# A change to a kernel

A Trainium2 kernel in raw Bass. Each change is traced through the code before it is run; then its result is given, and at the end why.

## The inputs

From the reference program:

~~~python
kernel_name = 'mk_xattn_ffn_d1_seqx_r4_246e97'
~~~

The reference program's inputs, by name, type and shape:

~~~text
x: float32 [2, 1024, 256]
ctx_1024: float32 [2, 77, 256]
L0_xattn_Wq: float32 [256, 256]
L0_xattn_bq: float32 [256]
L0_xattn_Wk: float32 [256, 256]
L0_xattn_bk: float32 [256]
L0_ffn_Wr: float32 [256, 8]
L0_ffn_W1: float32 [8, 256, 1024]
L0_ffn_b1: float32 [8, 1024]
L0_ffn_W2: float32 [8, 1024, 256]
L0_ffn_b2: float32 [8, 256]
~~~

## The kernel

This version passes the check below. Parts that the changes do not touch are left out, as marked.

~~~python
from contextlib import ExitStack
import concourse.bass as bass
from concourse import mybir
ALU = mybir.AluOpType
ACT = mybir.ActivationFunctionType
AXX = mybir.AxisListType.X
F32 = mybir.dt.float32
F16 = mybir.dt.float16
I32 = mybir.dt.int32
P = 128
D = 256
KD = D // P
B, S = 2, 1024
CTX = 77
E, F = 8, 1024
FC = F // P
TOKENS = B * S
TILES = TOKENS // P
TPB = S // P
GT = 4
GROUPS = TILES // GT
SLOTS = (TOKENS + E * (P - 1)) // P
MIN_SLOTS = TOKENS // P
ST = SLOTS + 1
ROW = D + 4
MEAN, RSTD, PMAX = D, D + 1, D + 2
EPS = 1e-5
ATT_SCALE = 1.0 / 32.0
XS = 64.0
WS = 64.0
HS = 16.0
WE = 2 * KD * F
PIECE = 1024
PIECES = E * 4
RING = 6
LATE_RING = 4
FAR = 8192.0
def build(nc, x, ctx, wq, bq, wk, bk, wr, w1, b1, w2, b2, out):
    assert SLOTS >= E and (TOKENS + 1) < FAR
    with ExitStack() as stack:
        def sb(name, shape, dt=F32):
            return stack.enter_context(nc.sbuf_tensor(name, shape, dt))
        def sem(name):
            return stack.enter_context(nc.semaphore(name))
        scratch = nc.dram_tensor("token_rows", [TOKENS + 1, ROW], F32, kind="Internal").ap()
        w1_pair = sb("w1_pair", [P, E * WE], F16)
        w2_pair = sb("w2_pair", [P, E * WE], F16)
        stage = sb("stage", [P, LATE_RING, PIECE])
        b2_rep = sb("b2_rep", [P, E * D])
        b1_T = sb("b1_T", [P, E * FC])
        gathered = sb("gathered", [P, SLOTS * ROW])
        xT = [gathered[:, g * 1024:(g + 1) * 1024].rearrange("p (k n) -> p k n", k=KD) for g in range(GROUPS)]
        probs = gathered[:, 4096:4096 + GT * 80].rearrange("p (j c) -> p j c", j=GT)
        wq_sb = gathered[:, 4416:4928].rearrange("p (k d) -> p k d", k=KD)
# ... lines 55 to 67 left out
        before = sb("before", [P, P], F16)
# ... lines 69 to 107 left out
        place = gathered[:, 4224:4352]
        more = sb("more", [P, E, TILES - 1])
        extra = sb("extra", [P, E])
        last = sb("last", [P, E])
        base = sb("base", [P, E])
        pos = sb("pos", [P, TILES], I32)
        pos_row = sb("pos_row", [P, TILES], I32)
        pos_rowf = sb("pos_rowf", [P, TILES])
        pos_slot = sb("pos_slot", [P, TILES], I32)
        slot_eq = gathered[:, 0:TILES * ST // 2].bitcast(F16).rearrange("p (t s) -> p t s", t=TILES)
        done_e = sb("done_e", [1, ST, E])
        slot_ef = sb("slot_ef", [1, ST])
        slot_w = sb("slot_w", [1, ST], I32)
        slot_b1 = sb("slot_b1", [1, ST], I32)
        slot_b2 = sb("slot_b2", [1, ST], I32)
        empty = sb("empty", [P, ST])
        from_row = sb("from_row", [P, ST], I32)
        to_row = sb("to_row", [P, ST], I32)
        out_sb = [probsT[:, i * D:(i + 1) * D] for i in range(2)]
        y_sb = sb("y_sb", [P, D])
        psum = stack.enter_context(nc.psum_tensor("psum", [P, 8, 512], F32))
        bank = [psum[:, i, :] for i in range(8)]
# ... lines 130 to 134 left out
        ps_total = bank[3][:, 256:384]
        ps_inv = bank[3][:, 384:384 + ST]
        ps_h = [[bank[0], bank[1]], [bank[2], bank[3]]]
        ps_x = [bank[4][:, 0:D], bank[6][:, 0:D]]
        ps_y = [bank[5], bank[7]]
        ctx_in, wk_in, wq_in, small_in, b1_in, b2_in = (sem(n) for n in (
            "ctx_in", "wk_in", "wq_in", "small_in", "b1_in", "b2_in"))
        x_in = [sem(f"x_in{g}") for g in range(GROUPS)]
        piece_in = [sem(f"piece_in{r}") for r in range(RING)]
        rows_out = [sem(f"rows_out{b}") for b in range(B)]
# ... lines 145 to 160 left out
        slot_ready, onehot_ready, onehot_by_pool, inv_ready, index_ready, table_ready = (sem(n) for n in (
            "slot_ready", "onehot_ready", "onehot_by_pool", "inv_ready", "index_ready", "table_ready"))
# ... lines 163 to 174 left out
        def place_of(i):
            if i >= EARLY_PIECES:
                return (i - EARLY_PIECES) % LATE_RING
            if i in POOL_PIECES:
                return LATE_RING + POOL_PIECES.index(i) % (RING - LATE_RING)
            return sum(n not in POOL_PIECES for n in range(i)) % LATE_RING
        def before_in_place(i):
            return max((n for n in range(i) if place_of(n) == place_of(i)), default=None)
        def piece_views(i):
# ... lines 184 to 187 left out
            if kind < 2:
                src = w1[e, kind * P:(kind + 1) * P, :]
                at = e * WE + kind * F
                return src, place, w1_pair[:, at:at + F], w1_pair[:, at + KD * F:at + (KD + 1) * F]
            half = (kind - 2) * (F // 2)
            src = w2[e, half:half + F // 2, :].rearrange("(c p) d -> p c d", p=P)
            at = e * WE + (kind - 2) * 2 * PIECE
            pair = w2_pair[:, at:at + 2 * PIECE].rearrange("p (c t d) -> p c t d", t=2, d=D)
            return src, place.rearrange("p (c d) -> p c d", d=D), pair[:, :, 0, :], pair[:, :, 1, :]
        def wait_split(engine, i):
            if i in POOL_PIECES:
                engine.wait_ge(lo_by_pool, POOL_PIECES.index(i) + 1)
            else:
                engine.wait_ge(lo_by_dve, sum(n not in POOL_PIECES for n in range(i + 1)))
        def wait_lo(engine, i):
            by_pool = sum(1 for n in range(i + 1) if n in POOL_PIECES)
            if by_pool:
                engine.wait_ge(lo_by_pool, by_pool)
            if i + 1 - by_pool:
                engine.wait_ge(lo_by_dve, i + 1 - by_pool)
        STATS = [("x", g) for g in range(GROUPS)] + [("x1", g) for g in range(GROUPS)]
        seq_of = {key: n for n, key in enumerate(STATS)}
        block = stack.enter_context(nc.Block())
        def slot_offsets(table, engine, width):
            _, values = nc.values_load_multi_w_load_instructions(
                table[0:1, 0:ST], engines=[engine], min_val=0, max_val=(E - 1) * width,
                skip_runtime_bounds_check_because="the table is clamped to the last expert where it is written")
            return values[:SLOTS], values[SLOTS]
        def steps_in_use(engine, in_use, step, last_step):
            def from_step(s):
                if s + 1 == SLOTS:
                    last_step(s)
                    return
                with engine.If(in_use > s + 1):
                    step(s)
                    from_step(s + 1)
                with engine.Else():
                    last_step(s)
            for s in range(MIN_SLOTS - 1):
                step(s)
            from_step(MIN_SLOTS - 1)
        @block.sync
        def _(sp):
            def load_x(g):
                b, i = divmod(g, TPB // GT)
                sp.dma_start(rows[:, g * GT:(g + 1) * GT, 0:D], x_v[b, i]).then_inc(x_in[g], 16)
            sp.dma_start(wk_sb, wk.rearrange("(k p) d -> p k d", p=P)).then_inc(wk_in, 16)
            sp.dma_start(ctx_sb[:, :, 0:D], ctx.rearrange("b c d -> c b d")).then_inc(ctx_in, 16)
            sp.dma_start(wq_sb, wq.rearrange("(k p) d -> p k d", p=P)).then_inc(wq_in, 16)
            load_x(0)
            sp.dma_start(wr_sb[:, :, :], wr.rearrange("(k p) e -> p k e", p=P)).then_inc(small_in, 16)
            with nc.allow_non_contiguous_dma(reason="two bias vectors of 256 elements"):
                sp.dma_start(bk_sb[:, :], bk.rearrange("(k p) -> p k", p=P)).then_inc(small_in, 16)
                sp.dma_start(bq_sb[:, :], bq.rearrange("(k p) -> p k", p=P)).then_inc(small_in, 16)
            sp.dma_start(b1_sb, b1.rearrange("e (c p) -> (e c) p", p=P)).then_inc(b1_in, 16)
            def load_piece(i):
                if before_in_place(i) is not None:
                    wait_split(sp, before_in_place(i))
                src, dst, _, _ = piece_views(i)
                sp.dma_start(dst, src).then_inc(piece_in[place_of(i)], 16)
            def store_rows(b):
                sp.wait_ge(rows_ready, b + 1)
                sp.dma_start(rows_v[b], rows[:, b * TPB:(b + 1) * TPB, :]).then_inc(rows_out[b], 16)
            def relay(s):
                sp.wait_ge(got[s % AHEAD], 16 * (s // AHEAD + 1))
                sp.sem_inc(landed, 1)
            for i in range(EARLY_PIECES + LATE_RING):
                load_piece(i)
                if i in LOAD_X_AFTER:
                    load_x(1 + LOAD_X_AFTER.index(i))
                if i == RING:
                    sp.wait_ge(filled, 1)
                    sp.dma_start(scratch[0:1, :], zero_row[:, :]).then_inc(zero_out, 16)
            store_rows(0)
            wait_lo(sp, EARLY_PIECES - 1)
            sp.dma_start(b2_rep[:, :], b2.rearrange("e d -> (e d)").partition_broadcast(P)).then_inc(b2_in, 16)
            store_rows(1)
            for s in range(SLOTS):
                relay(s)
                if AHEAD - 1 <= s < AHEAD - 1 + LATE_PIECES - LATE_RING:
                    load_piece(EARLY_PIECES + LATE_RING + s - (AHEAD - 1))
        @block.gpsimd
        def _(pool):
            pool.memset(zero_row[:, :], 0.0)
            pool.memset(ident[:, :], 0.0)
            pool.memset(before[:, :], 1.0)
            pool.memset(not_first[:, :], 1.0)
            pool.memset(ones16[:, :], 1.0)
            pool.memset(neg_mean, -1.0 / D)
            pool.memset(ones8[:, :], 1.0)
            pool.memset(neg_half[:, :], -0.5).then_inc(filled, 1)
            pool.wait_ge(filled, 1)
            pool.affine_select(out=ident[:, :], in_=ident[:, :], pattern=[[-1, P]], compare_op=ALU.not_equal,
                               fill=1.0, base=0, channel_multiplier=1).then_inc(consts, 1)
            pool.affine_select(out=before[:, :], in_=before[:, :], pattern=[[1, P]], compare_op=ALU.is_gt,
                               fill=0.0, base=0, channel_multiplier=-1)
            nf = not_first[:, :].rearrange("p (e t) -> p e t", e=E)
            pool.affine_select(out=nf, in_=nf, pattern=[[0, E], [1, TILES]], compare_op=ALU.is_gt,
                               fill=0.0, base=0, channel_multiplier=0)
            pool.iota(iota_r[:, :], pattern=[[1, P]], base=0, channel_multiplier=0,
                      allow_small_or_imprecise_dtypes=True)
            pool.iota(iota_s[:, :], pattern=[[1, ST]], base=0, channel_multiplier=0)
            pool.iota(token1[:, :].rearrange("p (b j) -> p b j", b=B), pattern=[[S, B], [1, TPB]], base=1,
                      channel_multiplier=TPB, allow_small_or_imprecise_dtypes=True)
            pool.iota(rev[:, :], pattern=[[-1, E]], base=E, channel_multiplier=0,
                      allow_small_or_imprecise_dtypes=True)
            pool.iota(steps128[:, :], pattern=[[P, TILES - 1]], base=P, channel_multiplier=0,
                      allow_small_or_imprecise_dtypes=True).then_inc(consts, 1)
            pieces = list(POOL_PIECES)
            def split(n):
                for _ in range(min(n, len(pieces))):
                    i = pieces.pop(0)
                    _, st, hi, lo = piece_views(i)
                    pool.wait_ge(piece_hi, i + 1)
                    pool.tensor_tensor(lo, st, hi, ALU.subtract).then_inc(lo_by_pool, 1)
            for n, (_, g) in enumerate(STATS):
                pool.wait_ge(var_ready, n + 1)
                pool.tensor_tensor(rows[:, g * GT:(g + 1) * GT, RSTD], rows[:, g * GT:(g + 1) * GT, RSTD],
                                   neg_half[:, :], ALU.pow).then_inc(rstd_ready, 1)
                split(SPLIT_POOL[n])
            def gather(s):
                pool.indirect_dma_start(
                    out=gathered[:, s * ROW:(s + 1) * ROW], out_offset=None, in_=scratch[:, :],
                    in_offset=bass.IndirectOffsetOnAxis(ap=from_row[:, s:s + 1], axis=0),
                    bounds_check=TOKENS, oob_is_err=False).then_inc(got[s % AHEAD], 16)
            pool.wait_ge(slot_ready, 1)
            for t in range(DVE_ONEHOTS, TILES):
                pool.tensor_scalar(row_onehot[:, t, :], iota_r[:, :], pos_rowf[:, t:t + 1], token1[:, t:t + 1],
                                   ALU.is_equal, ALU.mult).then_inc(onehot_by_pool, 1)
            pool.wait_ge(index_ready, 2)
            pool.wait_ge(zero_out, 16)
            for b in range(B):
                pool.wait_ge(rows_out[b], 16)
            for s in range(AHEAD):
                gather(s)
            pool.wait_ge(table_ready, 1)
            _, (in_use,) = nc.values_load_multi_w_load_instructions(
                slot_b1[0:1, SLOTS:ST], engines=[mybir.EngineType.Pool], min_val=MIN_SLOTS, max_val=SLOTS,
                skip_runtime_bounds_check_because="the number of slots is bounded by the shapes")
            def scatter(s):
                pool.wait_ge(out_ready, s + 1)
                pool.indirect_dma_start(
                    out=out_rows, out_offset=bass.IndirectOffsetOnAxis(ap=to_row[:, s:s + 1], axis=0),
                    in_=out_sb[s % 2], in_offset=None,
                    bounds_check=TOKENS - 1, oob_is_err=False).then_inc(stored[s % 2], 16)
            def step(s):
                for n in range(AHEAD + 2 * s, AHEAD + 2 * s + 2):
                    if n < SLOTS:
                        pool.wait_ge(got[n % AHEAD], 16 * (n // AHEAD))
                        gather(n)
                if s % 2 == 0:
                    split(1)
                scatter(s)
            def last_step(s):
                scatter(s)
                for q in range(2):
                    pool.wait_ge(stored[q], 16 * ((s + 2 - q) // 2))
            steps_in_use(pool, in_use, step, last_step)
        @block.scalar
        def _(act):
            def copy_xT(g):
                act.wait_ge(xT_ready, g + 1)
                for k in range(KD):
                    ins = nc.scalar.copy(xT[g][:, k, :], ps_xT[k][:, :])
                ins.then_inc(xT_copied, 1)
            def split_hi(i):
                _, st, hi, _ = piece_views(i)
                act.wait_ge(piece_in[place_of(i)], 16 * sum(place_of(n) == place_of(i) for n in range(i + 1)))
                if i in POOL_PIECES:
                    nc.scalar.activation(st, st, ACT.Copy, scale=WS).then_inc(piece_scaled, 1)
                    act.wait_ge(piece_scaled, POOL_PIECES.index(i) + 1)
                    nc.scalar.activation(hi, st, ACT.Copy).then_inc(piece_hi, 1)
                else:
                    nc.scalar.activation(hi, st, ACT.Copy, scale=WS).then_inc(piece_hi, 1)
            todo = list(range(EARLY_PIECES))
            def split(n):
                for _ in range(min(n, len(todo))):
                    split_hi(todo.pop(0))
            act.wait_ge(setup_T, 1)
            nc.scalar.copy(wkT[:, 0, :], bank[0][:, 0:D])
            nc.scalar.copy(wkT[:, 1, :], bank[1][:, 0:D])
            for b in range(B):
                nc.scalar.copy(ctxT[:, :, b * CTX:(b + 1) * CTX],
                               bank[2][:, b * 2 * CTX:(b + 1) * 2 * CTX].rearrange("p (k c) -> p k c", k=KD))
            act.wait_ge(setup_T, 2)
            nc.scalar.copy(b1_T[:, :], bank[3][:, 0:E * FC]).then_inc(setup_TC, 1)
            act.wait_ge(setup_k, 1)
            act.wait_ge(small_in, 48)
            for k in range(KD):
                ins = nc.scalar.activation(kT[:, k, :], bank[5][:, k * B * CTX:(k + 1) * B * CTX], ACT.Identity,
                                           bias=bk_sb[:, k:k + 1])
            ins.then_inc(setup_kC, 1)
            copy_xT(0)
            split(SPLIT_ACT[0])
            act.wait_ge(setup_q, 1)
            for k in range(KD):
                nc.scalar.copy(qkT[:, k, :, 0:CTX], bank[7][:, k * B * CTX:(k + 1) * B * CTX]
                               .rearrange("p (b c) -> p b c", b=B))
            nc.scalar.copy(qbias[:, :], bank[6][:, 0:B * CTX]).then_inc(setup_qC, 1)
            act.wait_ge(ctx_wr_ready, 1)
            nc.scalar.copy(ctx_sb[:, :, D:D + E], bank[5][0:CTX, 0:B * E].rearrange("c (b e) -> c b e", e=E)
                           ).then_inc(ctx_wr_copied, 1)
            def exps(g):
                act.wait_ge(nbias_ready, g + 1)
                if g:
                    act.wait_ge(pT_ready, g)
                for j in range(GT):
                    ins = nc.scalar.activation(probs[:, j, 0:CTX], scaled[:, j, :], ACT.Exp,
                                               bias=nbias[:, j:j + 1], scale=ATT_SCALE,
                                               accum_out=ssum[:, g * GT + j:g * GT + j + 1])
                ins.then_inc(exp_ready, 1)
            def copy_pT(g):
                act.wait_ge(pT_ready, g + 1)
                if g:
                    act.wait_ge(att_ready, g)
                nc.scalar.copy(probsT[0:CTX, :], ps_pT[0:CTX, :]).then_inc(pT_copied, 1)
            def logit_exp(b):
                act.wait_ge(ldiff_ready, b + 1)
                nc.scalar.activation(lexp[:, :, :], lscaled[:, :, :], ACT.Exp).then_inc(lexp_ready, 1)
            split(SPLIT_ACT[1])
            for g in range(GROUPS):
                exps(g)
                if g + 1 < GROUPS:
                    copy_xT(g + 1)
                split(SPLIT_ACT[2])
                copy_pT(g)
                split(SPLIT_ACT[3])
                if g == 2:
                    logit_exp(0)
            split(len(todo))
            todo = list(range(EARLY_PIECES, PIECES))
            logit_exp(1)
            def x_high(s):
                q = s % 2
                act.wait_ge(fT_ready, s + 1)
                if s >= 2:
                    act.wait_ge(mm1_ready, 2 * s - 2)
                nc.scalar.activation(x_hi[q], ps_x[q], ACT.Copy, scale=XS).then_inc(xhi_ready, 1)
            def gelus(s, half):
                q = s % 2
                act.wait_ge(mm1_ready, 2 * s + half + 1)
                if s >= 1:
                    act.wait_ge(hlo_ready, 2 * s - 1 + half)
                for c in range(half * 4, half * 4 + 4):
                    ins = nc.scalar.activation(h[:, c * P:(c + 1) * P], ps_h[q][half][:, (c % 4) * P:(c % 4 + 1) * P],
                                               ACT.Gelu, bias=b1_T[:, bass.ds(b1_at[s] + c, 1)],
                                               scale=1.0 / (XS * WS))
                ins.then_inc(gelu_ready, 1)
            act.wait_ge(chosen_ready, 2)
            nc.scalar.activation(nbias[:, 0:1], nbias[:, 1:2], ACT.Gelu)
            act.wait_ge(table_ready, 1)
            b1_at, in_use = slot_offsets(slot_b1, mybir.EngineType.Activation, FC)
            x_high(0)
            x_high(1)
            gelus(0, 0)
            def step(s):
                gelus(s, 1)
                if s + 2 < SLOTS:
                    x_high(s + 2)
                gelus(s + 1, 0)
                split(2 - s % 2)
            steps_in_use(act, in_use, step, lambda s: gelus(s, 1))
        @block.tensor
        def _(pe):
            def mm(o, lhsT, rhs, start, stop):
                return nc.tensor.matmul(o, lhsT, rhs, start=start, stop=stop)
            def transposes(g):
                pe.wait_ge(x_in[g], 16)
                if g:
                    pe.wait_ge(xT_copied, g)
                else:
                    pe.wait_ge(setup_TC, 1)
                for k in range(KD):
                    for j in range(GT):
                        ins = nc.tensor.transpose(ps_xT[k][:, j * P:(j + 1) * P],
                                                  rows[:, g * GT + j, k * P:(k + 1) * P], ident[:, :])
                ins.then_inc(xT_ready, 1)
# ... lines 465 to 476 left out
            pe.wait_ge(b1_in, 16)
            nc.tensor.transpose(bank[3][:, 0:E * FC], b1_sb, ident[0:E * FC, 0:E * FC]).then_inc(setup_T, 1)
            pe.wait_ge(small_in, 48)
            for k in range(KD):
# ... lines 481 to 505 left out
            def scores(g):
                b = g * GT // TPB
                pe.wait_ge(xT_copied, g + 1)
                if g:
                    pe.wait_ge(nbias_ready, g)
                for j in range(GT):
                    for k in range(KD):
                        ins = mm(ps_sc[:, j, 0:CTX + E], xT[g][:, k, j * P:(j + 1) * P], qkT[:, k, b, :],
                                 k == 0, k == KD - 1)
                ins.then_inc(score_ready, 1)
            def probs_T(g):
                pe.wait_ge(probs_ready, g + 1)
                if g:
                    pe.wait_ge(pT_copied, g)
                for j in range(GT):
                    ins = nc.tensor.transpose(ps_pT[0:CTX, j * P:(j + 1) * P], probs[:, j, 0:CTX], ident[:, :])
                ins.then_inc(pT_ready, 1)
            def attend(g):
                b = g * GT // TPB
                pe.wait_ge(pT_copied, g + 1)
                if g:
                    pe.wait_ge(x1_ready, g)
                for j in range(GT):
                    ins = mm(ps_att[:, j, :], probsT[0:CTX, j * P:(j + 1) * P], ctx_sb[:, b, :], True, True)
                ins.then_inc(att_ready, 1)
            pe.wait_ge(setup_qC, 1)
            pe.wait_ge(ctx_wr_copied, 1)
            scores(0)
            transposes(1)
            for g in range(GROUPS):
                if g + 1 < GROUPS:
                    scores(g + 1)
                probs_T(g)
                if g + 2 < GROUPS:
                    transposes(g + 2)
                attend(g)
            pe.wait_ge(chosen_ready, 2)
            pe.wait_ge(consts, 2)
            chosen_all = chosen[:, :, :].rearrange("p e t -> p (e t)")
            mm(ps_rank, before[:, :], chosen_all, True, True)
            mm(ps_total, ones16[:, :], chosen_all, True, True).then_inc(rank_ready, 1)
            pe.wait_ge(slot_ready, 2)
            for t in range(TILES):
                if t < DVE_ONEHOTS:
# ... lines 550 to 554 left out
            def slot_T(s):
                q = s % 2
                pe.wait_ge(xs_ready, s + 1)
                if s >= 2:
                    pe.wait_ge(xlo_ready, s - 1)
                for k in range(KD):
                    ins = nc.tensor.transpose(ps_x[q][:, k * P:(k + 1) * P], xs[q][:, k * P:(k + 1) * P], ident[:, :])
                ins.then_inc(fT_ready, 1)
            def w1_at(at, lo, k, c):
                return w1_pair[:, bass.ds(at + (lo * KD * F + k * F + c * P), P)]
            def w2_at(at, c, n):
                return w2_pair[:, bass.ds(at + c * 2 * D, n * D)]
            def addresses(after, this, c):
                if after is not None:
                    for k in range(KD):
                        for lo in range(2):
                            pe.lower_ap(w1_at(after, lo, k, c), for_matmul_weights=True)
                if this is not None:
                    pe.lower_ap(w2_at(this, c - 1, 2))
            def layer1(s, c):
                q = s % 2
                if c == 0:
                    pe.wait_ge(xlo_ready, s + 1)
                    if s < E:
                        wait_lo(pe, 4 * s + 3)
                if c % 4 == 0 and s >= 2:
                    pe.wait_ge(gelu_ready, 2 * s - 3 + c // 4)
                o = ps_h[q][c // 4][:, (c % 4) * P:(c % 4 + 1) * P]
                terms = [(lo, v, k) for k in range(KD) for lo, v in ((1, x_hi[q]), (0, x_lo[q]), (0, x_hi[q]))]
                for n, (lo, v, k) in enumerate(terms):
                    ins = mm(o, w1_at(w_at[s], lo, k, c), v[:, k * P:(k + 1) * P], n == 0, n == len(terms) - 1)
                if c % 4 == 3:
                    ins.then_inc(mm1_ready, 1)
            def layer2(s, c):
                q, hc = s % 2, slice(c * P, (c + 1) * P)
                if c == 0 and s >= 2:
                    pe.wait_ge(y_ready, s - 1)
                if c % 4 == 0:
                    pe.wait_ge(hlo_ready, 2 * s + c // 4 + 1)
                both = [lambda: mm(ps_y[q][:, :], h_hi[q][:, hc], w2_at(w_at[s], c, 2), c == 0, c == FC - 1),
                        lambda: mm(ps_y[q][:, 0:D], h_lo[q][:, hc], w2_at(w_at[s], c, 1), False, False)]
                for product in (both if c == 0 else both[::-1]):
                    ins = product()
                if c == FC - 1:
                    ins.then_inc(mm2_ready, 1)
            pe.wait_ge(table_ready, 1)
            w_at, in_use = slot_offsets(slot_w, mybir.EngineType.PE, WE)
            slot_T(0)
            slot_T(1)
            for c in range(FC):
                addresses(w_at[0], None, c)
                layer1(0, c)
            def step(s):
                for c in range(FC + 1):
                    addresses(w_at[s + 1] if c < FC else None, w_at[s] if c else None, c)
                    if c < FC:
                        layer1(s + 1, c)
                    if c == 1 and s + 2 < SLOTS:
                        slot_T(s + 2)
                    if c:
                        layer2(s, c - 1)
            def last_step(s):
                for c in range(FC):
                    addresses(None, w_at[s], c + 1)
                    layer2(s, c)
            steps_in_use(pe, in_use, step, last_step)
        @block.vector
        def _(dve):
            steps = [0]
            def link(ins):
                steps[0] += 1
                ins.then_inc(dve_step, 1)
                dve.wait_ge(dve_step, steps[0])
            def split_lo(i):
                _, st, hi, lo = piece_views(i)
                dve.wait_ge(piece_hi, i + 1)
                nc.vector.scalar_tensor_tensor(lo, st, WS, hi, ALU.mult, ALU.subtract
                                               ).then_inc(lo_by_dve, 1)
            todo = [i for i in range(EARLY_PIECES) if i not in POOL_PIECES]
            def split(n):
                for _ in range(min(n, len(todo))):
                    split_lo(todo.pop(0))
            def stats_of(g):
                for j in range(GT):
                    ins = nc.vector.bn_stats(stats[:, j, :], rows[:, g * GT + j, 0:D])
                link(ins)
                for j in range(GT):
                    ins = nc.vector.bn_aggr(rows[:, g * GT + j, MEAN:MEAN + 2], stats[:, j, :])
                link(ins)
                nc.vector.tensor_scalar(rows[:, g * GT:(g + 1) * GT, RSTD], rows[:, g * GT:(g + 1) * GT, RSTD],
                                        EPS, None, ALU.add).then_inc(var_ready, 1)
# ... lines 646 to 660 left out
            def normalise(g):
                dve.wait_ge(exp_ready, g + 1)
                link(nc.vector.reciprocal(rsum[:, :], ssum[:, g * GT:(g + 1) * GT]))
                nc.vector.tensor_tensor(probs[:, :, 0:CTX], probs[:, :, 0:CTX],
                                        rsum[:, :].unsqueeze(2).to_broadcast([P, GT, CTX]), ALU.mult
                                        ).then_inc(probs_ready, 1)
            def add_logits(g):
                dve.wait_ge(att_ready, g + 1)
                tiles = slice(g * GT, (g + 1) * GT)
                nc.vector.tensor_tensor(logits[:, tiles, :], ps_att[:, :, D:D + E], logit_x[:, tiles, :], ALU.add
                                        ).then_inc(logits_ready, 1)
            def add_attention(g):
                dve.wait_ge(xT_ready, g + 1)
                tiles = slice(g * GT, (g + 1) * GT)
                nc.vector.tensor_tensor(rows[:, tiles, 0:D], ps_att[:, :, 0:D], rows[:, tiles, 0:D], ALU.add
                                        ).then_inc(x1_ready, 1)
                dve.wait_ge(x1_ready, g + 1)
            def route(b):
                tiles = slice(b * TPB, (b + 1) * TPB)
                dve.wait_ge(logits_ready, (b + 1) * TPB // GT)
                link(nc.vector.reduce_max(lmax[:, :], logits[:, tiles, :], AXX))
                link(nc.vector.tensor_tensor(ldiff[:, :, :], logits[:, tiles, :],
                                             lmax[:, :].unsqueeze(2).to_broadcast([P, TPB, E]), ALU.subtract))
                link(nc.vector.scalar_tensor_tensor(lrev[:, :, :], ldiff[:, :, :], 0.0,
                                                    rev[:, :].unsqueeze(1).to_broadcast([P, TPB, E]),
                                                    ALU.is_equal, ALU.mult))
                link(nc.vector.reduce_max(lrmax[:, :], lrev[:, :, :], AXX))
                nc.vector.tensor_tensor(chosen[:, :, tiles].rearrange("p e t -> p t e"), lrev[:, :, :],
                                        lrmax[:, :].unsqueeze(2).to_broadcast([P, TPB, E]),
                                        ALU.is_equal).then_inc(chosen_ready, 1)
            def scale_logits(b):
                tiles = slice(b * TPB, (b + 1) * TPB)
                dve.wait_ge(rstd_ready, seq_of["x1", (b + 1) * TPB // GT - 1] + 1)
                if b:
                    dve.wait_ge(lexp_ready, b)
                nc.vector.tensor_tensor(lscaled[:, :, :], ldiff[:, :, :],
                                        rows[:, tiles, RSTD:RSTD + 1].to_broadcast([P, TPB, E]),
                                        ALU.mult).then_inc(ldiff_ready, 1)
            def largest_prob(b):
                tiles = slice(b * TPB, (b + 1) * TPB)
                dve.wait_ge(lexp_ready, b + 1)
                link(nc.vector.reduce_sum(lsum[:, :], lexp[:, :, :], AXX))
                nc.vector.reciprocal(rows[:, tiles, PMAX], lsum[:, :]).then_inc(rows_ready, 1)
# ... lines 704 to 715 left out
            dve.wait_ge(wr_mean_ready, 1)
            link(nc.vector.tensor_tensor(wr_sb[:, :, :], wr_sb[:, :, :],
                                         bank[4][:, 0:E].unsqueeze(1).to_broadcast([P, KD, E]), ALU.add))
            nc.vector.tensor_copy(qkT[:, :, :, CTX:CTX + E], wr_sb[:, :, :].unsqueeze(2).to_broadcast([P, KD, B, E])
                                  ).then_inc(wr_centred, 1)
            for g in range(2):
                dve.wait_ge(x_in[g], 16)
                stats_of(g)
                split(SPLIT_DVE[g])
            for g in range(GROUPS):
                if g == 0:
                    dve.wait_ge(setup_qC, 1)
                scale_scores(g)
                if g + 2 < GROUPS:
                    dve.wait_ge(x_in[g + 2], 16)
                    stats_of(g + 2)
                split(SPLIT_DVE[2])
                normalise(g)
                if g:
                    add_logits(g - 1)
                    add_attention(g - 1)
                    stats_of(g - 1)
                split(SPLIT_DVE[3])
                if g == 2:
                    route(0)
                    scale_logits(0)
                    split(1)
                    largest_prob(0)
            split(len(todo))
            todo = [i for i in range(EARLY_PIECES, PIECES) if i not in POOL_PIECES]
            add_logits(GROUPS - 1)
            route(1)
            add_attention(GROUPS - 1)
            dve.wait_ge(rank_ready, 1)
            link(nc.vector.tensor_tensor_scan(upto[:, :], not_first[:, :], ps_total, 0.0, ALU.mult, ALU.add))
            stats_of(GROUPS - 1)
            counts = upto[:, :].rearrange("p (e t) -> p e t", e=E)[:, :, TILES - 1:TILES]
            link(nc.vector.tensor_tensor(more[:, :, :], counts.to_broadcast([P, E, TILES - 1]),
                                         steps128[:, :].unsqueeze(1).to_broadcast([P, E, TILES - 1]), ALU.is_gt))
            nc.vector.tensor_tensor(place[:, :], upto[:, :], ps_total, ALU.subtract)
            link(nc.vector.reduce_sum(extra[:, :], more[:, :, :], AXX))
            nc.vector.tensor_tensor(place[:, :], place[:, :], ps_rank, ALU.add)
            link(nc.vector.tensor_tensor_scan(last[:, :], ones8[:, :], extra[:, :], 0.0, ALU.add, ALU.add))
            scale_logits(1)
            link(nc.vector.scalar_tensor_tensor(base[:, :], last[:, :], -1.0, extra[:, :], ALU.add, ALU.subtract))
            place3 = place[:, :].rearrange("p (e t) -> p e t", e=E)
            link(nc.vector.scalar_tensor_tensor(place3, base[:, :].unsqueeze(2).to_broadcast([P, E, TILES]), float(P),
                                                place3, ALU.mult, ALU.add))
            link(nc.vector.tensor_tensor(place3, place3, chosen[:, :, :], ALU.mult))
            with nc.allow_low_precision(reason="a sum of integers below 2^24, one of them not zero"):
                link(nc.vector.reduce_sum(pos[:, :], place3.rearrange("p e t -> p t e"), AXX))
            largest_prob(1)
            link(nc.vector.tensor_scalar(pos_row[:, :], pos[:, :], P - 1, None, ALU.bitwise_and))
            nc.vector.tensor_copy(pos_rowf[:, :], pos_row[:, :]).then_inc(slot_ready, 1)
            link(nc.vector.tensor_scalar(pos_slot[:, :], pos[:, :], P.bit_length() - 1, None, ALU.logical_shift_right))
            nc.vector.tensor_tensor(slot_eq[:, :, :], iota_s[:, :].unsqueeze(1).to_broadcast([P, TILES, ST]),
                                    pos_slot[:, :].unsqueeze(2).to_broadcast([P, TILES, ST]), ALU.is_equal
                                    ).then_inc(slot_ready, 1)
            for t in range(DVE_ONEHOTS):
                nc.vector.tensor_scalar(row_onehot[:, t, :], iota_r[:, :], pos_rowf[:, t:t + 1], token1[:, t:t + 1],
                                        ALU.is_equal, ALU.mult).then_inc(onehot_ready, 1)
            link(nc.vector.tensor_tensor(done_e[:, :, :], last[0:1, :].unsqueeze(1).to_broadcast([1, ST, E]),
                                         iota_s[0:1, :].unsqueeze(2).to_broadcast([1, ST, E]), ALU.is_le))
            link(nc.vector.reduce_sum(slot_ef[:, :], done_e[:, :, :], AXX))
            for table, width in ((slot_w, WE), (slot_b1, FC), (slot_b2, D)):
                nc.vector.tensor_scalar(table[:, 0:SLOTS], slot_ef[:, 0:SLOTS], float(E - 1), float(width),
                                        ALU.min, ALU.mult)
                ins = nc.vector.tensor_copy(table[:, SLOTS:ST], last[0:1, E - 1:E])
            ins.then_inc(table_ready, 1)
            dve.wait_ge(inv_ready, 1)
            nc.vector.tensor_copy(from_row[:, :], ps_inv).then_inc(index_ready, 1)
            link(nc.vector.tensor_scalar(empty[:, :], ps_inv, 0.0, FAR, ALU.is_equal, ALU.mult))
            nc.vector.scalar_tensor_tensor(to_row[:, :], ps_inv, -1.0, empty[:, :], ALU.add, ALU.add
                                           ).then_inc(index_ready, 1)
            def col(s, c, n=1):
                return gathered[:, s * ROW + c:s * ROW + c + n]
            def slot_norm(s):
                dve.wait_ge(landed, s + 1)
                if s >= 2:
                    dve.wait_ge(fT_ready, s - 1)
                nc.vector.tensor_scalar(xs[s % 2], col(s, 0, D), col(s, MEAN), col(s, RSTD),
                                        ALU.subtract, ALU.mult).then_inc(xs_ready, 1)
            def x_low(s):
                dve.wait_ge(xhi_ready, s + 1)
                nc.vector.scalar_tensor_tensor(x_lo[s % 2], ps_x[s % 2], XS, x_hi[s % 2], ALU.mult, ALU.subtract
                                               ).then_inc(xlo_ready, 1)
            def h_split(s, half):
                q, part = s % 2, slice(half * F // 2, (half + 1) * F // 2)
                dve.wait_ge(gelu_ready, 2 * s + half + 1)
                if s >= 2:
                    dve.wait_ge(mm2_ready, s - 1)
                nc.vector.tensor_scalar(h_hi[q][:, part], h[:, part], HS, None, ALU.mult).then_inc(hhi_ready, 1)
                dve.wait_ge(hhi_ready, 2 * s + half + 1)
                nc.vector.scalar_tensor_tensor(h_lo[q][:, part], h[:, part], HS, h_hi[q][:, part],
                                               ALU.mult, ALU.subtract).then_inc(hlo_ready, 1)
            def finish(s):
                q = s % 2
                if s >= 1:
                    dve.wait_ge(out_ready, s)
                dve.wait_ge(mm2_ready, s + 1)
                nc.vector.scalar_tensor_tensor(y_sb[:, :], ps_y[q][:, 0:D], 1.0 / (HS * WS),
                                               b2_rep[:, bass.ds(b2_at[s], D)], ALU.mult, ALU.add).then_inc(y_half, 1)
                dve.wait_ge(y_half, s + 1)
                nc.vector.scalar_tensor_tensor(y_sb[:, :], ps_y[q][:, D:2 * D], 1.0 / (HS * WS), y_sb[:, :],
                                               ALU.mult, ALU.add).then_inc(y_ready, 1)
                dve.wait_ge(y_ready, s + 1)
                if s >= 2:
                    dve.wait_ge(stored[q], 16 * (s // 2))
                nc.vector.scalar_tensor_tensor(out_sb[q], y_sb[:, :], col(s, PMAX), col(s, 0, D),
                                               ALU.mult, ALU.add).then_inc(out_ready, 1)
            dve.wait_ge(b2_in, 16)
            dve.wait_ge(table_ready, 1)
            b2_at, in_use = slot_offsets(slot_b2, mybir.EngineType.DVE, D)
            slot_norm(0)
            slot_norm(1)
            x_low(0)
            x_low(1)
            slot_norm(2)
            h_split(0, 0)
            def step(s):
                h_split(s, 1)
                if s + 2 < SLOTS:
                    x_low(s + 2)
                if s >= 1:
                    finish(s - 1)
                h_split(s + 1, 0)
                split(1)
                if s + 3 < SLOTS:
                    slot_norm(s + 3)
            def last_step(s):
                h_split(s, 1)
                finish(s - 1)
                finish(s)
            steps_in_use(dve, in_use, step, last_step)
POOL_PIECES = (2, 6, 10, 14, 18, 22, 24, 27, 30)
SPLIT_POOL = (0, 1, 1, 1, 1, 1, 1, 0)
LATE_PIECES = 9
EARLY_PIECES = PIECES - LATE_PIECES
SPLIT_ACT = (1, 5, 3, 2)
SPLIT_DVE = (1, 2, 2, 2)
LOAD_X_AFTER = (1, 2, 3)
DVE_ONEHOTS = 12
AHEAD = 4
_INS = ["x", "ctx_1024", "L0_xattn_Wq", "L0_xattn_bq", "L0_xattn_Wk", "L0_xattn_bk", "L0_ffn_Wr", "L0_ffn_W1",
        "L0_ffn_b1", "L0_ffn_W2", "L0_ffn_b2"]
def kernel(**inputs):
    import numpy as _np
    import concourse.bacc as _bacc
    from concourse import mybir as _mybir
    from concourse.bass_utils import run_bass_kernel_spmd as _run
    nc = _bacc.Bacc("TRN2", target_bir_lowering=False, num_devices=1)
    arrays, args = {}, []
    for name in _INS:
        a = _np.ascontiguousarray(inputs[name])
        arrays[f"in_{name}_dram"] = a
        args.append(nc.dram_tensor(f"in_{name}_dram", a.shape, _mybir.dt.from_np(a.dtype), kind="ExternalInput").ap())
    args.append(nc.dram_tensor("out_0_dram", (B, S, D), F32, kind="ExternalOutput").ap())
    build(nc, *args)
    r = _run(nc, [arrays], core_ids=[0])
    return r.results[0]["out_0_dram"]
~~~

## The check

Each version is built for the chip and then run in the instruction-level simulator with its race detector on. The run must end, and the outputs must be finite and agree with the reference within bounds. A version can fail by a data race, a semaphore race, a deadlock, NaN or inf, wrong values, a read of memory that it has not written, or a refusal by the build. The simulator fills memory that was never written with NaN and refuses most reads of bytes that still belong to an earlier tile.

## Change 1, to the kernel above

~~~diff
--- before.py
+++ after.py
@@ -21,7 +21,8 @@
 GROUPS = TILES // GT
 SLOTS = (TOKENS + E * (P - 1)) // P
 MIN_SLOTS = TOKENS // P
-ST = SLOTS + 1
+IN_USE, IN_TIME = SLOTS, SLOTS + 1
+ST = SLOTS + 2
 ROW = D + 4
 MEAN, RSTD, PMAX = D, D + 1, D + 2
 EPS = 1e-5
@@ -117,6 +118,9 @@
         slot_eq = gathered[:, 0:TILES * ST // 2].bitcast(F16).rearrange("p (t s) -> p t s", t=TILES)
         done_e = sb("done_e", [1, ST, E])
         slot_ef = sb("slot_ef", [1, ST])
+        late_first = sb("late_first", [1, len(LATE_FIRST)])
+        late_ok = sb("late_ok", [1, len(LATE_FIRST)])
+        in_time_f = sb("in_time_f", [1, 1])
         slot_w = sb("slot_w", [1, ST], I32)
         slot_b1 = sb("slot_b1", [1, ST], I32)
         slot_b2 = sb("slot_b2", [1, ST], I32)
@@ -212,7 +216,7 @@
             _, values = nc.values_load_multi_w_load_instructions(
                 table[0:1, 0:ST], engines=[engine], min_val=0, max_val=(E - 1) * width,
                 skip_runtime_bounds_check_because="the table is clamped to the last expert where it is written")
-            return values[:SLOTS], values[SLOTS]
+            return values[:SLOTS], values[IN_USE], values[IN_TIME]
         def steps_in_use(engine, in_use, step, last_step):
             def from_step(s):
                 if s + 1 == SLOTS:
@@ -262,10 +266,23 @@
             wait_lo(sp, EARLY_PIECES - 1)
             sp.dma_start(b2_rep[:, :], b2.rearrange("e d -> (e d)").partition_broadcast(P)).then_inc(b2_in, 16)
             store_rows(1)
-            for s in range(SLOTS):
+            for s in range(AHEAD):
                 relay(s)
-                if AHEAD - 1 <= s < AHEAD - 1 + LATE_PIECES - LATE_RING:
-                    load_piece(EARLY_PIECES + LATE_RING + s - (AHEAD - 1))
+            more = range(EARLY_PIECES + LATE_RING, PIECES)
+            sp.wait_ge(table_ready, 1)
+            _, (in_time,) = nc.values_load_multi_w_load_instructions(
+                slot_b1[0:1, IN_TIME:ST], engines=[mybir.EngineType.SP], min_val=0, max_val=len(LATE_FIRST),
+                skip_runtime_bounds_check_because="it counts the late experts")
+            with sp.If(in_time > len(LATE_FIRST) - 1):
+                for s in range(AHEAD, SLOTS):
+                    if s - AHEAD < len(more):
+                        load_piece(more[s - AHEAD])
+                    relay(s)
+            with sp.Else():
+                for i in more:
+                    load_piece(i)
+                for s in range(AHEAD, SLOTS):
+                    relay(s)
         @block.gpsimd
         def _(pool):
             pool.memset(zero_row[:, :], 0.0)
@@ -289,6 +306,8 @@
             pool.iota(iota_s[:, :], pattern=[[1, ST]], base=0, channel_multiplier=0)
             pool.iota(token1[:, :].rearrange("p (b j) -> p b j", b=B), pattern=[[S, B], [1, TPB]], base=1,
                       channel_multiplier=TPB, allow_small_or_imprecise_dtypes=True)
+            pool.iota(late_first[:, :], pattern=[[4, len(LATE_FIRST)]], base=LATE_FIRST[0], channel_multiplier=0,
+                      allow_small_or_imprecise_dtypes=True)
             pool.iota(rev[:, :], pattern=[[-1, E]], base=E, channel_multiplier=0,
                       allow_small_or_imprecise_dtypes=True)
             pool.iota(steps128[:, :], pattern=[[P, TILES - 1]], base=P, channel_multiplier=0,
@@ -322,7 +341,7 @@
                 gather(s)
             pool.wait_ge(table_ready, 1)
             _, (in_use,) = nc.values_load_multi_w_load_instructions(
-                slot_b1[0:1, SLOTS:ST], engines=[mybir.EngineType.Pool], min_val=MIN_SLOTS, max_val=SLOTS,
+                slot_b1[0:1, IN_USE:IN_USE + 1], engines=[mybir.EngineType.Pool], min_val=MIN_SLOTS, max_val=SLOTS,
                 skip_runtime_bounds_check_because="the number of slots is bounded by the shapes")
             def scatter(s):
                 pool.wait_ge(out_ready, s + 1)
@@ -335,8 +354,6 @@
                     if n < SLOTS:
                         pool.wait_ge(got[n % AHEAD], 16 * (n // AHEAD))
                         gather(n)
-                if s % 2 == 0:
-                    split(1)
                 scatter(s)
             def last_step(s):
                 scatter(s)
@@ -405,17 +422,17 @@
                 act.wait_ge(ldiff_ready, b + 1)
                 nc.scalar.activation(lexp[:, :, :], lscaled[:, :, :], ACT.Exp).then_inc(lexp_ready, 1)
             split(SPLIT_ACT[1])
+            copy_xT(1)
             for g in range(GROUPS):
                 exps(g)
-                if g + 1 < GROUPS:
-                    copy_xT(g + 1)
+                if g + 2 < GROUPS:
+                    copy_xT(g + 2)
+                if g == GROUPS - 1:
+                    logit_exp(0)
                 split(SPLIT_ACT[2])
                 copy_pT(g)
                 split(SPLIT_ACT[3])
-                if g == 2:
-                    logit_exp(0)
             split(len(todo))
-            todo = list(range(EARLY_PIECES, PIECES))
             logit_exp(1)
             def x_high(s):
                 q = s % 2
@@ -436,7 +453,7 @@
             act.wait_ge(chosen_ready, 2)
             nc.scalar.activation(nbias[:, 0:1], nbias[:, 1:2], ACT.Gelu)
             act.wait_ge(table_ready, 1)
-            b1_at, in_use = slot_offsets(slot_b1, mybir.EngineType.Activation, FC)
+            b1_at, in_use, in_time = slot_offsets(slot_b1, mybir.EngineType.Activation, FC)
             x_high(0)
             x_high(1)
             gelus(0, 0)
@@ -445,8 +462,16 @@
                 if s + 2 < SLOTS:
                     x_high(s + 2)
                 gelus(s + 1, 0)
-                split(2 - s % 2)
-            steps_in_use(act, in_use, step, lambda s: gelus(s, 1))
+            def step_and_split(s):
+                step(s)
+                if EARLY_PIECES + s < PIECES:
+                    split_hi(EARLY_PIECES + s)
+            with act.If(in_time > len(LATE_FIRST) - 1):
+                steps_in_use(act, in_use, step_and_split, lambda s: gelus(s, 1))
+            with act.Else():
+                for i in range(EARLY_PIECES, PIECES):
+                    split_hi(i)
+                steps_in_use(act, in_use, step, lambda s: gelus(s, 1))
         @block.tensor
         def _(pe):
             def mm(o, lhsT, rhs, start, stop):
@@ -532,12 +557,13 @@
             pe.wait_ge(ctx_wr_copied, 1)
             scores(0)
             transposes(1)
+            transposes(2)
             for g in range(GROUPS):
                 if g + 1 < GROUPS:
                     scores(g + 1)
                 probs_T(g)
-                if g + 2 < GROUPS:
-                    transposes(g + 2)
+                if g + 3 < GROUPS:
+                    transposes(g + 3)
                 attend(g)
             pe.wait_ge(chosen_ready, 2)
             pe.wait_ge(consts, 2)
@@ -575,8 +601,10 @@
                 q = s % 2
                 if c == 0:
                     pe.wait_ge(xlo_ready, s + 1)
-                    if s < E:
-                        wait_lo(pe, 4 * s + 3)
+                    if s == 0:
+                        wait_lo(pe, EARLY_PIECES - 1)
+                    if s in LATE_FIRST:
+                        wait_split(pe, EARLY_PIECES + 4 * LATE_FIRST.index(s) + 3)
                 if c % 4 == 0 and s >= 2:
                     pe.wait_ge(gelu_ready, 2 * s - 3 + c // 4)
                 o = ps_h[q][c // 4][:, (c % 4) * P:(c % 4 + 1) * P]
@@ -598,7 +626,7 @@
                 if c == FC - 1:
                     ins.then_inc(mm2_ready, 1)
             pe.wait_ge(table_ready, 1)
-            w_at, in_use = slot_offsets(slot_w, mybir.EngineType.PE, WE)
+            w_at, in_use, _ = slot_offsets(slot_w, mybir.EngineType.PE, WE)
             slot_T(0)
             slot_T(1)
             for c in range(FC):
@@ -739,10 +767,9 @@
                 if g == 2:
                     route(0)
                     scale_logits(0)
-                    split(1)
+                if g == GROUPS - 1:
                     largest_prob(0)
             split(len(todo))
-            todo = [i for i in range(EARLY_PIECES, PIECES) if i not in POOL_PIECES]
             add_logits(GROUPS - 1)
             route(1)
             add_attention(GROUPS - 1)
@@ -776,11 +803,15 @@
                                         ALU.is_equal, ALU.mult).then_inc(onehot_ready, 1)
             link(nc.vector.tensor_tensor(done_e[:, :, :], last[0:1, :].unsqueeze(1).to_broadcast([1, ST, E]),
                                          iota_s[0:1, :].unsqueeze(2).to_broadcast([1, ST, E]), ALU.is_le))
+            link(nc.vector.tensor_tensor(late_ok[:, :], last[0:1, E - 1 - len(LATE_FIRST):E - 1], late_first[:, :],
+                                         ALU.is_ge))
+            nc.vector.reduce_sum(in_time_f[:, :], late_ok[:, :], AXX)
             link(nc.vector.reduce_sum(slot_ef[:, :], done_e[:, :, :], AXX))
             for table, width in ((slot_w, WE), (slot_b1, FC), (slot_b2, D)):
                 nc.vector.tensor_scalar(table[:, 0:SLOTS], slot_ef[:, 0:SLOTS], float(E - 1), float(width),
                                         ALU.min, ALU.mult)
-                ins = nc.vector.tensor_copy(table[:, SLOTS:ST], last[0:1, E - 1:E])
+                nc.vector.tensor_copy(table[:, IN_USE:IN_USE + 1], last[0:1, E - 1:E])
+                ins = nc.vector.tensor_copy(table[:, IN_TIME:ST], in_time_f[:, :])
             ins.then_inc(table_ready, 1)
             dve.wait_ge(inv_ready, 1)
             nc.vector.tensor_copy(from_row[:, :], ps_inv).then_inc(index_ready, 1)
@@ -825,34 +856,41 @@
                                                ALU.mult, ALU.add).then_inc(out_ready, 1)
             dve.wait_ge(b2_in, 16)
             dve.wait_ge(table_ready, 1)
-            b2_at, in_use = slot_offsets(slot_b2, mybir.EngineType.DVE, D)
+            b2_at, in_use, in_time = slot_offsets(slot_b2, mybir.EngineType.DVE, D)
             slot_norm(0)
             slot_norm(1)
             x_low(0)
             x_low(1)
             slot_norm(2)
             h_split(0, 0)
-            def step(s):
+            def step(s, late=False):
                 h_split(s, 1)
                 if s + 2 < SLOTS:
                     x_low(s + 2)
                 if s >= 1:
                     finish(s - 1)
                 h_split(s + 1, 0)
-                split(1)
+                if late and EARLY_PIECES + s < PIECES:
+                    split_lo(EARLY_PIECES + s)
                 if s + 3 < SLOTS:
                     slot_norm(s + 3)
             def last_step(s):
                 h_split(s, 1)
                 finish(s - 1)
                 finish(s)
-            steps_in_use(dve, in_use, step, last_step)
-POOL_PIECES = (2, 6, 10, 14, 18, 22, 24, 27, 30)
-SPLIT_POOL = (0, 1, 1, 1, 1, 1, 1, 0)
-LATE_PIECES = 9
+            with dve.If(in_time > len(LATE_FIRST) - 1):
+                steps_in_use(dve, in_use, lambda s: step(s, late=True), last_step)
+            with dve.Else():
+                for i in range(EARLY_PIECES, PIECES):
+                    split_lo(i)
+                steps_in_use(dve, in_use, step, last_step)
+POOL_PIECES = (3, 8, 13, 18)
+SPLIT_POOL = (0, 0, 1, 1, 1, 1, 0, 0)
+LATE_FIRST = (5, 9, 13)
+LATE_PIECES = 4 * len(LATE_FIRST)
 EARLY_PIECES = PIECES - LATE_PIECES
-SPLIT_ACT = (1, 5, 3, 2)
-SPLIT_DVE = (1, 2, 2, 2)
+SPLIT_ACT = (1, 4, 2, 2)
+SPLIT_DVE = (1, 1, 2, 2)
 LOAD_X_AFTER = (1, 2, 3)
 DVE_ONEHOTS = 12
 AHEAD = 4
~~~

### Trace

1. The diff in order.
   - Constants: `ST` goes from 24 to 25; `IN_USE` = 23 and `IN_TIME` = 24 are added.
   - SBUF: `late_first` [1,3], `late_ok` [1,3] and `in_time_f` [1,1] are added.
   - `slot_offsets` returns a third value.
   - SP: relays 0..3, a wait on `table_ready`, a load of `in_time`, then an If/Else placing the loads of pieces 24..31.
   - Pool: a new iota fills `late_first`, `in_use` is loaded from `IN_USE`, and the late `split(1)` goes.
   - ACT: `copy_xT` runs two groups ahead, `logit_exp(0)` moves to g = 3, and late splits sit in an If/Else.
   - PE: `transposes` runs one group earlier, and `layer1` waits differently for weights.
   - DVE: the `split(1)` at g = 2 goes, `largest_prob(0)` moves to g = 3, the new table entries are written, and late splits sit in an If/Else.
   - Piece schedule: `POOL_PIECES` = (3, 8, 13, 18), `SPLIT_POOL` changes, `LATE_PIECES` = 12 so `EARLY_PIECES` = 20, `SPLIT_ACT` = (1, 4, 2, 2), `SPLIT_DVE` = (1, 1, 2, 2).

2. Shapes. `SLOTS` = (2048 + 8·127)//128 = 3064//128 = 23. `slot_eq` takes 16·25//2 = 200 fp32 columns of `gathered`. `ps_inv` takes columns 384..408 of bank 3, inside 512.

3. New scalars. `late_first` is 5, 9, 13 from the iota. It precedes the Pool increment that brings `consts` to 2, PE waits `consts, 2` before the rank matmuls, and DVE waits `rank_ready` before reading it. `late_ok` is linked before `reduce_sum(in_time_f...)`. The next reduce is linked behind that one. The Trainium skill's VectorE page says a DVE read after write without a semaphore is unsafe except with an intervening op; here a later op's completion is waited for on a strict FIFO queue. The operands are fp32 [1,3] slices on partition 0. Closed.

4. Ring places. The non-Pool early pieces are 0,1,2,4,5,6,7,9,10,11,12,14,15,16,17,19, sixteen of them. Places cycle 0..3, so piece 15 holds place 0, 16 place 1, 17 place 2 and 19 place 3. Pieces 20..23 then wait for 15, 16, 17 and 19 respectively. Pool pieces 3, 8, 13, 18 use places 4, 5, 4, 5. Load 13 needs `lo_by_pool` 1 and load 18 needs 2. `piece_views` is partly left out; `place_of` is printed.

5. ACT's early splits by hand. The printed ACT block has no gap, and `split_hi` adds one to `piece_hi` per piece, in order.
   - `split(SPLIT_ACT[0])`: piece 0, total 1.
   - `split(SPLIT_ACT[1])`: 1..4, total 5.
   - g = 0: 5,6 before `copy_pT(0)`, total 7; 7,8 after, total 9.
   - g = 1: 9,10, total 11; then 11,12 after `copy_pT(1)`, total 13.
   - g = 2: 13,14, total 15; then 15,16 after `copy_pT(2)`, total 17.
   - g = 3: 17,18, total 19; `copy_pT(3)`; then 19, total 20.

6. DVE's early splits by hand; `split_lo(i)` waits `piece_hi, i + 1`.
   - The two stats groups: piece 0, then piece 1.
   - g = 0: 2,4 (needs 5), `normalise(0)`, then 5,6 (needs 7).
   - g = 1: 7,9 (needs 10), `normalise(1)`, then 10,11 (needs 12).
   - g = 2: 12,14 (needs 15), `normalise(2)`, then 15,16 (needs 17).
   - g = 3: `split(SPLIT_DVE[2])` takes the remaining two, 17 and 19. Piece 19 needs `piece_hi` 20. Only then does `normalise(3)` follow.

7. Can ACT supply each total before it needs something from DVE that is still behind that split?
   - g = 0: total 5 precedes the ACT loop. Total 7 is reached before `copy_pT(0)`.
   - g = 1: DVE needs 10 before `normalise(1)`. ACT reaches 11 after `exps(1)` and `copy_xT(3)`. The latter needs `transposes(3)`, which PE issues after `probs_T(0)`, and that needs only `normalise(0)`. Satisfied.
   - g = 2: DVE needs 15 before `normalise(2)`, and ACT reaches 15 before `copy_pT(2)`. Load 13 needs Pool's split of piece 3, which waits `var_ready` 3 and `piece_hi` 4, both past. Satisfied.
   - g = 3: DVE needs 20 before `normalise(3)`, while ACT has only 19 before `copy_pT(3)`.

8. Following g = 3. ACT's `copy_pT(3)` executes `act.wait_ge(pT_ready, g + 1)`, which is 4. The only fourth increment comes from PE's `probs_T(3)`, which first executes `pe.wait_ge(probs_ready, g + 1)`, also 4. That increment is on the `tensor_tensor` in DVE's `normalise(3)`. DVE cannot reach it, being at `dve.wait_ge(piece_hi, 20)` for piece 19. The increment to 20 is ACT's `split_hi(19)`, behind `copy_pT(3)`. The cycle is DVE → ACT → PE → DVE.

9. Could an unseen line break it? DVE lines 646 to 660 (the body of `scale_scores`) and 704 to 715 are left out. An extra split there would move piece 19 earlier in DVE's order, making the wait no easier. The printed ACT block fixes `piece_hi` at 19 at that point. Could the schedule vary? No: every count is static and no data-dependent branch precedes this point.

10. Does the same hand count accept the version before? There `EARLY_PIECES` is 23 and `SPLIT_ACT` (1, 5, 3, 2) takes pieces 21 and 22 before `copy_pT(3)`, total 23. DVE's g = 3 split is piece 21 alone, since the removed `split(1)` at g = 2 took piece 20; it needs 22. No cycle. The method therefore separates the two versions.

11. Remaining places, briefly. The moved `logit_exp(0)` waits `ldiff_ready` 1, from `scale_logits(0)` at g = 2. That needs `rstd_ready` 6, and Pool first passes the split of piece 13 with `piece_hi` 14, which is met. `largest_prob(0)` at g = 3 sits behind the cycle. The new `transposes(2)` waits `xT_copied` 2, supplied by the new `copy_xT(1)`. Late pieces: SP's If and Else both load 24..31; in the Else, load 24 waits for DVE's split of 20, done before DVE's slot loop. PE's `wait_split` at slots 5, 9, 13 names pieces 23, 27, 31, whose `lo_by_dve` counts are 20, 24, 28. The If/Else code is never reached.

12. Weighing. The new shapes, scalars and late-piece waits show no fault. The early schedule closes a three-engine cycle at g = 3, on every input and every schedule, before any routed slot runs. The forecast is a deadlock, with DVE waiting for `piece_hi` 20, ACT for `pT_ready` 4 and PE for `probs_ready` 4.

Verdict before the run: it deadlocks (chance of passing: 3 in 100).

### Result

The version deadlocked.

~~~text
DeadlockException: Deadlock detected!
simulate(): machine quiescent with 23 timeline(s) still parked — deadlock:
  core 0 I-106: parked on SemWait { wait: SyncWait { sync_type: semaphore, id: 133, ant_name: Some("lo_by_dve"), wait_mode: sem_ge_imm, wait_value: Some(16), wait_reg: None }, receive_overhead_ns: 0 }
  core 0 I-11177: parked on SemWait { wait: SyncWait { sync_type: semaphore, id: 132, ant_name: Some("piece_hi"), wait_mode: sem_ge_imm, wait_value: Some(20), wait_reg: None }, receive_overhead_ns: 7 }
  core 0 I-281: parked on SemWait { wait: SyncWait { sync_type: semaphore, id: 136, ant_name: Some("var_ready"), wait_mode: sem_ge_imm, wait_value: Some(7), wait_reg: None }, receive_overhead_ns: 35 }
[cut]
~~~

## Trying a fix

Step 8 found it. The message parks DVE on `piece_hi` 20, SP on `lo_by_dve` 16 for piece 23 and Pool on `var_ready` 7; the rest is cut. `SPLIT_ACT` must supply split 20 before `copy_pT(3)`; raising its second entry keeps DVE's schedule.

~~~diff
--- before.py
+++ after.py
@@ -890,5 +890,5 @@
 LATE_PIECES = 4 * len(LATE_FIRST)
 EARLY_PIECES = PIECES - LATE_PIECES
-SPLIT_ACT = (1, 4, 2, 2)
+SPLIT_ACT = (1, 5, 2, 2)
 SPLIT_DVE = (1, 1, 2, 2)
 LOAD_X_AFTER = (1, 2, 3)
~~~

ACT's totals become 1 and 6, then 8, 12, 16 and 20 before the four `copy_pT` calls, so piece 19 no longer waits on `normalise(3)`. Load 5 needs DVE's split of 0, load 15 its split of 10, and load 19 its split of 14, all reached earlier. The new risk is the late If/Else and the overlays in left-out lines, which the deadlock hid. The printed late waits hold on the likely branch. Chance of passing: 85 in 100.

The patched version passed the check.

The run confirms that the wait cycle is gone and that nothing it hid fails on the branches taken; the patched version was not run on a chip. The patch cures the fault and adds no wait. ACT now does one more split before `exps(0)`; every part of the change but the second entry of `SPLIT_ACT` stays. Moving DVE's last two early splits behind `normalise(3)` would also open the cycle.

## Why change 1 failed

The rule comes from the code: a count must be reachable without passing a wait that depends on work of the waiter that is still behind its own wait. Before the change, step 10's quotas kept ACT's total one above what DVE needed at the last stage. A chip would hang too, since the waits are static; the Trainium skill's page on debugging hangs names unsatisfiable semaphore waits as a cause.

The trace in hindsight. The forecast of a deadlock was right, and steps 5 to 8 decided it. The control count in step 10 holds when recounted. Step 9 touched the left-out lines, including the body of `scale_scores`, and rightly did not rest on them.

The If/Else code and the loads of pieces 24 to 31 were not reached in the failing run. The patched version keeps them unchanged and passed, which settles them only in the simulator and only for the branches that the check's inputs took.

Step 12's finding of no fault in the late-piece waits holds for the Else branch too. There DVE runs `x_low(0)` and `x_low(1)` before the late splits, and PE waits for late pieces first at slot 5. Every expert takes at least one slot, so slot 0 or 1 cannot belong to expert 5 or later, and `layer1` there reads no late weights. The patch leaves this as it is.

To carry over. When work interleaved on two engines is redistributed by per-stage quotas, recount the producer's cumulative total at each point where it waits, through any third engine, on the consumer. At any such point a total one short of what the consumer needs first can close a cycle; here it did so at the last stage.
